# A change to a kernel

A Trainium2 kernel in raw Bass. Each change is traced through the code before it is run; then its result is given, and at the end why.

## The inputs

From the reference program:

~~~python
kernel_name = 'mk_macaron_d1_jaxref_r4_d4a4eb'
~~~

The reference program's inputs, by name, type and shape:

~~~text
L0_attn_x: float32 [2, 2048, 256]
L0_attn_norm_w: float32 [256]
L0_attn_W_in: float32 [1024, 256]
L0_attn_conv_w: float32 [512, 1, 4]
L0_attn_conv_b: float32 [512]
L0_attn_W_dt: float32 [512, 512]
L0_attn_b_dt: float32 [512]
L0_attn_W_B: float32 [16, 512]
L0_attn_W_C: float32 [16, 512]
L0_attn_A_log: float32 [512, 16]
L0_attn_D_param: float32 [512]
L0_attn_W_out: float32 [256, 512]
L0_attn_residual_scale: float32 []
L0_ffn_w1: float32 [1024, 256]
L0_ffn_b1: float32 [1024]
L0_ffn_w2: float32 [256, 1024]
L0_ffn_b2: float32 [256]
~~~

## The kernel

This version passes the check below. Parts that the changes do not touch are left out, as marked.

~~~python
from contextlib import ExitStack
import concourse.bass as bass
from concourse import mybir
F32 = mybir.dt.float32
ALU = mybir.AluOpType
ACT = mybir.ActivationFunctionType
P = 128
B, L, D = 2, 2048, 256
E = 512
N = 16
H = 1024
TAPS = 4
KD, KE, KH = D // P, E // P, H // P
TT = 256
TILES = L // TT
G = B * TT // P
COLS = B * TT
S = 10
W = S + 1
ROWS = KE * B * N
CB = 12
CT = CB * S
BLOCKS = -(-L // S)
PAIRS_BODY = 12
BODY = 2 * CB
TURNS = BLOCKS // BODY
TAIL = -(-(BLOCKS - TURNS * BODY) // 2) * 2
CHUNKS = 2 * TURNS + -(-TAIL // CB)
LP = ((CHUNKS + 1) * CB + 1) * S + 8
HALF = CT // 2
SPLIT = G // 2
DT_MID, DT_HALF = (0.1 + 0.001) / 2, (0.1 - 0.001) / 2
A_HALF = 5.0
DTA_HALF = 8.0
SHARP = 0.5
CLAMP = 20.0
BUFS = 2
FIRST = 1
# ... lines 39 to 46 left out
    def __init__(self, eng, sem, per, turn):
        self.eng, self.sem, self.base, self.n, self.per = eng, sem, turn * per + FIRST, 0, per
    def add(self, ins):
        self.n += 1
        ins.then_inc(self.sem, 1)
    def sync(self):
        self.eng.wait_ge(self.sem, self.base + self.n)
    def done(self):
        assert self.n == self.per, (self.n, self.per)
def hold(eng, settled, sem, value):
    if not isinstance(value, int):
        value = eng.to_reg(value)
        eng.wait_ge(*settled)
    eng.wait_ge(sem, value)
class FfnWeights:
    def __init__(self, nc, ctx, dram, tag):
        def sb(name, shape):
            return ctx.enter_context(nc.sbuf_tensor(f"{tag}_{name}", shape, F32))
        def sem(name):
            return ctx.enter_context(nc.semaphore(f"{tag}_{name}"))
        self.dram = dram
        self.s1 = sb("s1", [P, KD, H])
        self.s2 = sb("s2", [P, KH, D])
        self.a1 = sb("a1", [P, KH])
        self.b1 = sb("b1", [P, KH])
        self.a2 = sb("a2", [P, D])
        self.b2 = sb("b2", [P, D])
        self.ident = sb("ident", [P, P])
        self.ones = sb("ones", [P, P])
        self.mhalf = sb("mhalf", [P, G])
        self.w1_in = sem("w1_in")
        self.w2_in = sem("w2_in")
        self.loaded = sem("w_loaded")
        self.abs1 = sem("w_abs1")
        self.abs2 = sem("w_abs2")
        self.sum2 = sem("w_sum2")
        self.signs = sem("w_signs")
        self.consts = sem("w_consts")
        self.filled = sem("w_filled")
        self.ready = sem("w_ready")
    def load(self, sp, w1n):
        d = self.dram
        sp.dma_start(self.s2[:], d["w2T"].rearrange("(k p) d -> p k d", p=P)).then_inc(self.w2_in, 16)
        sp.dma_start(w1n[:], d["w1"].rearrange("(m p) k -> p m k", p=P)).then_inc(self.w1_in, 16)
        sp.dma_start(self.s1[:], d["w1T"].rearrange("(k p) h -> p k h", p=P)).then_inc(self.loaded, 16)
        sp.dma_start(self.b1[:], d["b1"]).then_inc(self.loaded, 16)
        sp.dma_start(self.b2[:], d["b2"].broadcast_to([P, D])).then_inc(self.loaded, 16)
    def on_act(self, act, w1n, w2abs):
        act.wait_ge(self.w2_in, 16)
        act.activation(w2abs[:], self.s2[:], ACT.Abs).then_inc(self.abs2, 1)
        act.wait_ge(self.w1_in, 16)
        for m in range(KH):
            act.activation(w1n[:, m, :], w1n[:, m, :], ACT.Abs,
                           accum_out=self.a1[:, m:m + 1]).then_inc(self.abs1, 1)
        act.wait_ge(self.loaded, 48)
        act.activation(self.s1[:], self.s1[:], ACT.Sign).then_inc(self.signs, 1)
        act.wait_ge(self.abs2, 1)
        act.activation(self.s2[:], self.s2[:], ACT.Sign).then_inc(self.signs, 1)
    def on_pool(self, pool):
        pool.memset(self.ident[:], 0.0).then_inc(self.filled, 1)
        pool.memset(self.ones[:], 1.0).then_inc(self.filled, 1)
        pool.memset(self.mhalf[:], -0.5).then_inc(self.filled, 1)
        pool.wait_ge(self.filled, 3)
        pool.affine_select(out=self.ident[:], in_=self.ident[:], compare_op=ALU.not_equal, fill=1.0,
                           base=0, pattern=[[-1, P]], channel_multiplier=1).then_inc(self.consts, 1)
    def on_pe(self, pe, w2abs, psum):
        pe.wait_ge(self.consts, 1)
        pe.wait_ge(self.abs2, 1)
        for k in range(KH):
            mm = pe.matmul(psum, self.ones[:], w2abs[:, k, :], start=(k == 0), stop=(k == KH - 1))
        mm.then_inc(self.sum2, 1)
    def on_dve(self, dve, psum):
        dve.wait_ge(self.abs1, KH)
        dve.wait_ge(self.loaded, 48)
        dve.tensor_scalar(self.a1[:], self.a1[:], 1.0 / D, None, ALU.mult).then_inc(self.ready, 1)
        dve.tensor_scalar(self.b2[:], self.b2[:], 0.5, None, ALU.mult).then_inc(self.ready, 1)
        dve.wait_ge(self.sum2, 1)
        dve.tensor_scalar(self.a2[:], psum, 0.5 / H, None, ALU.mult).then_inc(self.ready, 1)
        dve.wait_ge(self.ready, 3)
class RowNorm:
    STEPS = 3 * G + 1 - G
    def __init__(self, nc, ctx, tag, eps, mhalf, consts):
        self.st = ctx.enter_context(nc.sbuf_tensor(f"{tag}_st", [P, G, 6], F32))
        self.mv = ctx.enter_context(nc.sbuf_tensor(f"{tag}_mv", [P, G, 2], F32))
        self.ve = ctx.enter_context(nc.sbuf_tensor(f"{tag}_ve", [P, G], F32))
        self.rs = ctx.enter_context(nc.sbuf_tensor(f"{tag}_rs", [P, G], F32))
        self.var_ready = ctx.enter_context(nc.semaphore(f"{tag}_var_ready"))
        self.rstd_ready = ctx.enter_context(nc.semaphore(f"{tag}_rstd_ready"))
        self.eps, self.mhalf, self.consts = eps, mhalf, consts
    def stats(self, dve, ch, src, i):
        for g in range(G):
            ch.add(dve.bn_stats(self.st[:, g, :], src[:, g, :]))
        hold(dve, (self.consts, 1), ch.sem, ch.base + ch.n)
        for g in range(G):
            ch.add(dve.bn_aggr(self.mv[:, g, :], self.st[:, g, :]))
        ch.sync()
        dve.tensor_scalar(self.ve[:], self.mv[:, :, 1], self.eps, None, ALU.add).then_inc(self.var_ready, 1)
    def on_pool(self, pool, i):
        pool.wait_ge(self.var_ready, i + 1)
        pool.tensor_tensor(self.rs[:], self.ve[:], self.mhalf, ALU.pow).then_inc(self.rstd_ready, 1)
    def apply(self, dve, src, dst, i, done):
        dve.wait_ge(self.rstd_ready, i + 1)
        for g in range(G):
            dve.tensor_scalar(dst[:, g, :], src[:, g, :], self.mv[:, g, 0:1], self.rs[:, g:g + 1],
                              ALU.subtract, ALU.mult).then_inc(done, 1)
class Ffn:
    DVE_STEPS = 2 * G
    def __init__(self, nc, ctx, tag, w, psT, psM, psO):
        def sb(name, shape):
            return ctx.enter_context(nc.sbuf_tensor(f"{tag}_{name}", shape, F32))
        def sem(name):
            return ctx.enter_context(nc.semaphore(f"{tag}_{name}"))
        self.w, self.psT, self.psM, self.psO = w, psT, psM, psO
        self.xn = sb("xn", [P, G, D])
        self.xb = sb("xb", [P, G, D])
        self.xT = sb("xT", [P, KD, COLS])
        self.g = sb("g", [P, KH, COLS])
        self.norm = RowNorm(nc, ctx, f"{tag}_ln", 1e-5, w.mhalf[:], w.consts)
        self.chain = sem("dve_chain")
        self.kept = sem("kept")
        self.xn_ready = sem("xn_ready")
        self.xb_ready = sem("xb_ready")
        self.turned = sem("turned")
        self.xT_ready = sem("xT_ready")
        self.up_done = sem("up_done")
        self.gelu_done = sem("gelu_done")
        self.down_done = sem("down_done")
        self.scaled = sem("scaled")
        self.dst_ready = sem("dst_ready")
    def primed(self):
        return [self.turned, self.down_done, self.scaled, self.chain, self.xn_ready, self.kept,
                self.dst_ready]
    def dve_in(self, dve, src, i):
        ch = Chain(dve, self.chain, self.DVE_STEPS, i)
        self.norm.stats(dve, ch, src, i)
        dve.wait_ge(self.turned, FIRST + i * KD)
        self.norm.apply(dve, src, self.xn, i, self.xn_ready)
    def dve_keep(self, dve, src, i):
        dve.tensor_tensor(self.xb[:], src[:], self.w.b2[:].unsqueeze(1).broadcast_to([P, G, D]),
                          ALU.add).then_inc(self.kept, 1)
    def pe_in(self, pe, i):
        pe.wait_ge(self.xn_ready, FIRST + i * G + G)
        for k in range(KD):
            for g in range(G):
                mm = pe.transpose(self.psT[:, k, g * P:(g + 1) * P], self.xn[:, g, k * P:(k + 1) * P],
                                  self.w.ident[:])
            mm.then_inc(self.turned, 1)
    def act_in(self, act, i):
        for k in range(KD):
            act.wait_ge(self.turned, FIRST + i * KD + k + 1)
            act.activation(self.xT[:, k, :], self.psT[:, k, :], ACT.Copy).then_inc(self.xT_ready, 1)
    def pe_up(self, pe, i):
        pe.wait_ge(self.xT_ready, i * KD + KD)
        for m in range(KH):
            if m >= 2:
                pe.wait_ge(self.gelu_done, i * KH + m - 1)
            for k in range(KD):
                mm = pe.matmul(self.psM[:, m % 2, :], self.w.s1[:, k, m * P:(m + 1) * P], self.xT[:, k, :],
                               start=(k == 0), stop=(k == KD - 1))
            mm.then_inc(self.up_done, 1)
    def act_up(self, act, i):
        for m in range(KH):
            act.wait_ge(self.up_done, i * KH + m + 1)
            if m == 0:
                act.wait_ge(self.down_done, FIRST + i)
            act.activation(self.g[:, m, :], self.psM[:, m % 2, :], ACT.Gelu, bias=self.w.b1[:, m:m + 1],
                           scale=self.w.a1[:, m:m + 1]).then_inc(self.gelu_done, 1)
    def pe_down(self, pe, i, g0=0, g1=G):
        if g0 == 0:
            pe.wait_ge(self.gelu_done, i * KH + KH)
            pe.wait_ge(self.scaled, FIRST + i)
        for g in range(g0, g1):
            for k in range(KH):
                mm = pe.matmul(self.psO[:, g, :], self.g[:, k, g * P:(g + 1) * P], self.w.s2[:, k, :],
                               start=(k == 0), stop=(k == KH - 1))
        if g1 == G:
            mm.then_inc(self.down_done, 1)
    def dve_out(self, dve, dst, i):
        dve.wait_ge(self.down_done, FIRST + i + 1)
        dve.tensor_tensor(dst[:], self.psO[:], self.w.a2[:].unsqueeze(1).broadcast_to([P, G, D]),
                          ALU.mult).then_inc(self.scaled, 1)
        dve.wait_ge(self.scaled, FIRST + i + 1)
        dve.wait_ge(self.kept, FIRST + i + 1)
        dve.tensor_tensor(dst[:], dst[:], self.xb[:], ALU.add).then_inc(self.dst_ready, 1)
def pre_stage(nc, dram):
    with ExitStack() as ctx:
        def sb(name, shape):
            return ctx.enter_context(nc.sbuf_tensor(name, shape, F32))
        def sem(name):
            return ctx.enter_context(nc.semaphore(name))
        psT = ctx.enter_context(nc.psum_tensor("p_psT", [P, KD, COLS], F32))
        psM = ctx.enter_context(nc.psum_tensor("p_psM", [P, 2, COLS], F32))
        psB = ctx.enter_context(nc.psum_tensor("p_psB", [P, 2, COLS], F32))
        psO = ctx.enter_context(nc.psum_tensor("p_psO", [P, G, D], F32))
        w = FfnWeights(nc, ctx, dram, "fa")
        ffn = Ffn(nc, ctx, "fa", w, psT, psM, psO)
        ln2 = RowNorm(nc, ctx, "ln2", 1e-5, w.mhalf[:], w.consts)
        win = sb("win", [P, KD, 2 * E])
        wdt = sb("wdt", [P, KE, E])
        wbc = sb("wbc", [P, KE, 2 * N])
        convw = sb("convw", [P, KE, TAPS])
        convb = sb("convb", [P, KE])
        bdt = sb("bdt", [P, KE])
        normw = sb("normw", [P, KD])
        dtbias = sb("dtbias", [P, 1])
        xt = sb("xt", [P, G, D])
# ... lines 253 to 259 left out
        rr = sb("rr", [P, G])
        zT = sb("zT", [P, KD, COLS])
        xbuf = sb("xbuf", [P, KE, B, TAPS - 1 + TT])
        sg = sb("sg", [P, KE, COLS])
        cv = sb("cv", [P, KE, COLS])
        xc = sb("xc", [P, KE, COLS])
        v = sb("v", [P, KE, COLS])
        e = sb("e", [P, KE, COLS])
        dt = sb("dt", [P, KE, COLS])
        u = sb("u", [P, KE, COLS])
        bcs = sb("bcs", [2 * N, COLS])
        w1n = u[:].rearrange("p a (c k) -> p (a c) k", k=D)
        w2abs = v[:].rearrange("p a (c k) -> p (a c) k", k=D)
        pad = cv
        p_loaded = sem("p_loaded")
        bias_set = sem("bias_set")
        padded = sem("padded")
        pad_zero = sem("pad_zero")
        x_in = sem("x_in")
        z_ready = sem("z_ready")
# ... lines 280 to 301 left out
        DVE_B = 2 * G + G + (TAPS - 1) * KE + 1
        ACT_B = 2
        NP = 2 * KE + KE + 1
        def steps(i):
            return bass.ds(i * TT, TT)
        with nc.Block() as block:
            @block.sync
            def _(sp):
                def load_x(i):
                    hold(sp, (w.loaded, 48), ffn.xn_ready, FIRST + i * G)
                    hold(sp, (w.loaded, 48), ffn.kept, FIRST + i)
                    for b in range(B):
                        sp.dma_start(xt[:, 2 * b:2 * b + 2, :],
                                     dram["x"][b, steps(i), :].rearrange("(h p) d -> p h d", p=P)
                                     ).then_inc(x_in, 16)
                w.load(sp, w1n)
                load_x(0)
                for dst, src in ((win[:], dram["winT"].rearrange("(k p) m -> p k m", p=P)),
                                 (wdt[:], dram["wdtT"].rearrange("(k p) m -> p k m", p=P)),
                                 (wbc[:], dram["wbcT"].rearrange("(k p) m -> p k m", p=P)),
                                 (convw[:], dram["convw"]), (convb[:], dram["convb"]),
                                 (bdt[:], dram["bdt"]), (normw[:], dram["normw"])):
                    sp.dma_start(dst, src).then_inc(p_loaded, 16)
                sp.wait_ge(pad_zero, 1)
                n = LP - L
                zero = pad[:].rearrange("p a c -> p (a c)")[:, 0:KE * B * n].rearrange("p (a c) -> p a c", c=n)
                sp.dma_start(dram["dt"][:, :, L:LP], zero).then_inc(padded, 16)
                sp.dma_start(dram["u"][:, :, L:LP], zero).then_inc(padded, 16)
                sp.dma_start(dram["bc"][:, :, L:LP], zero[0:2 * N, 0:B, :]).then_inc(padded, 16)
                def store(name, tile, done, i):
                    sp.dma_start(dram[name][:, :, steps(i)],
                                 tile.rearrange("p a (b t) -> p (a b) t", b=B)).then_inc(done, 16)
                def body(i, ahead):
                    if ahead == 2:
                        load_x(i + 2)
                    hold(sp, (w.loaded, 48), r_ready, FIRST + i + 1)
                    for b in range(B):
                        sp.dma_start(dram["r"][b, steps(i), :].rearrange("(h p) d -> p h d", p=P),
                                     r[:, 2 * b:2 * b + 2, :]).then_inc(r_out, 16)
                    hold(sp, (w.loaded, 48), proj_read, FIRST + i * NP + 2 * KE)
                    store("sg", sg[:], sg_out, i)
                    hold(sp, (w.loaded, 48), xc_ready, FIRST + i + 1)
                    store("xc", xc[:], xc_out, i)
                    hold(sp, (w.loaded, 48), proj_read, FIRST + i * NP + NP)
                    sp.dma_start(dram["bc"][:, :, steps(i)],
                                 bcs[:].rearrange("p (b t) -> p b t", b=B)).then_inc(bc_out, 16)
                    hold(sp, (w.loaded, 48), dt_ready, FIRST + i + 1)
                    store("dt", dt[:], dt_out, i)
                    hold(sp, (w.loaded, 48), u_ready, FIRST + i + 1)
                    store("u", u[:], u_out, i)
                load_x(1)
                with sp.Fori(0, TILES - 2) as i:
                    body(i, 2)
                body(TILES - 2, 1)
                body(TILES - 1, 0)
                sp.wait_ge(padded, 48)
                for s, n in ((r_out, 32), (sg_out, 16), (xc_out, 16), (bc_out, 16), (dt_out, 16), (u_out, 16)):
                    sp.wait_ge(s, FIRST + n * TILES)
            @block.gpsimd
            def _(pool):
                w.on_pool(pool)
                def body(i, ahead):
                    ln2.on_pool(pool, i)
                    pool.wait_ge(ms_ready, i + 1)
                    pool.tensor_tensor(rr[:], v2[:], w.mhalf[:], ALU.pow).then_inc(rms_ready, 1)
                    if ahead == 2:
                        ffn.norm.on_pool(pool, i + 2)
                ffn.norm.on_pool(pool, 0)
                ffn.norm.on_pool(pool, 1)
                with pool.Fori(0, TILES - 2) as i:
                    body(i, 2)
                body(TILES - 2, 1)
                body(TILES - 1, 0)
            @block.tensor
            def _(pe):
                w.on_pe(pe, w2abs, psO[:, 0, :])
                pe.wait_ge(w.signs, 2)
                pe.wait_ge(w.ready, 3)
                def body(i, ahead):
                    if ahead:
                        pe.wait_ge(zT_ready, FIRST + i * KD)
                        ffn.pe_in(pe, i + 1)
                        ffn.pe_up(pe, i + 1)
                    pe.wait_ge(zn_ready, i * G + G)
                    for k in range(KD):
                        for g in range(G):
                            mm = pe.transpose(psT[:, k, g * P:(g + 1) * P], zn[:, g, k * P:(k + 1) * P],
                                              w.ident[:])
                        mm.then_inc(z_turned, 1)
                    pe.wait_ge(zT_ready, FIRST + i * KD + KD)
                    for m in range(2 * KE):
                        pe.wait_ge(proj_read, FIRST + (i * NP + m - 1 if m >= 2 else i * NP))
                        for k in range(KD):
                            mm = pe.matmul(psB[:, m % 2, :], win[:, k, m * P:(m + 1) * P], zT[:, k, :],
                                           start=(k == 0), stop=(k == KD - 1))
                        mm.then_inc(proj_done, 1)
                    if ahead:
                        ffn.pe_down(pe, i + 1, 0, SPLIT)
                    pe.wait_ge(xc_ready, FIRST + i + 1)
                    for m in range(KE):
                        pe.wait_ge(proj_read, FIRST + i * NP + 2 * KE + m - 1)
                        for k in range(KE):
                            mm = pe.matmul(psB[:, m % 2, :], wdt[:, k, m * P:(m + 1) * P], xc[:, k, :],
                                           start=(k == 0), stop=(k == KE - 1))
                        mm.then_inc(proj_done, 1)
                    pe.wait_ge(proj_read, FIRST + i * NP + 3 * KE - 1)
                    for k in range(KE):
                        mm = pe.matmul(psB[0:2 * N, 0, :], wbc[:, k, :], xc[:, k, :],
                                       start=(k == 0), stop=(k == KE - 1))
                    mm.then_inc(proj_done, 1)
                    if ahead:
                        ffn.pe_down(pe, i + 1, SPLIT, G)
                ffn.pe_in(pe, 0)
                ffn.pe_up(pe, 0)
                ffn.pe_down(pe, 0)
                pe.wait_ge(p_loaded, 16 * 7)
                with pe.Fori(0, TILES - 2) as i:
                    body(i, 2)
                body(TILES - 2, 1)
                body(TILES - 1, 0)
            @block.scalar
            def _(act):
                w.on_act(act, w1n, w2abs)
                act.wait_ge(w.ready, 3)
                def body(i, ahead):
                    ch = Chain(act, act_chain, ACT_B, i)
                    if ahead:
                        ffn.act_up(act, i + 1)
                    for k in range(KD):
                        act.wait_ge(z_turned, FIRST + i * KD + k + 1)
                        act.activation(zT[:, k, :], psT[:, k, :], ACT.Copy,
                                       scale=normw[:, k:k + 1]).then_inc(zT_ready, 1)
                    act.wait_ge(halo_done, i + 1)
                    act.wait_ge(sg_out, FIRST + i * 16)
                    for m in range(2 * KE):
                        act.wait_ge(proj_done, i * NP + m + 1)
                        if m < KE:
                            act.activation(xbuf[:, m, :, TAPS - 1:], psB[:, m % 2, :].rearrange("p (b t) -> p b t", b=B),
                                           ACT.Copy).then_inc(proj_read, 1)
                        else:
                            act.activation(sg[:, m - KE, :], psB[:, m % 2, :], ACT.Silu).then_inc(proj_read, 1)
                    act.wait_ge(conv_done, i * KE + KE)
                    act.wait_ge(xc_out, FIRST + i * 16)
                    act.wait_ge(u_ready, FIRST + i)
                    act.activation(xc[:], cv[:], ACT.Silu).then_inc(xc_ready, 1)
                    for m in range(KE):
                        act.wait_ge(proj_done, i * NP + 2 * KE + m + 1)
                        act.activation(v[:, m, :], psB[:, m % 2, :], ACT.Identity,
                                       bias=bdt[:, m:m + 1]).then_inc(proj_read, 1)
                    act.wait_ge(proj_done, i * NP + NP)
                    act.wait_ge(bc_out, FIRST + i * 16)
                    act.activation(bcs[:], psB[0:2 * N, 0, :], ACT.Copy).then_inc(proj_read, 1)
                    act.wait_ge(proj_read, FIRST + i * NP + NP - 1)
                    act.wait_ge(dt_ready, FIRST + i)
                    ch.add(act.activation(e[:], v[:], ACT.Abs))
                    ch.sync()
                    ch.add(act.activation(e[:], e[:], ACT.Exp, scale=-1.0))
                    ch.sync()
                    act.activation(e[:], e[:], ACT.Ln, bias=w.ones[:, 0:1]).then_inc(l_ready, 1)
                    if ahead == 2:
                        ffn.act_in(act, i + 2)
                    act.wait_ge(sp_ready, i + 1)
                    act.activation(e[:], v[:], ACT.Tanh, scale=SHARP / (DT_HALF + 1e-8),
                                   bias=dtbias[:]).then_inc(th_ready, 1)
                    ch.done()
                ffn.act_in(act, 0)
                ffn.act_up(act, 0)
                ffn.act_in(act, 1)
                act.wait_ge(p_loaded, 16 * 7)
                act.wait_ge(bias_set, 1)
                with act.Fori(0, TILES - 2) as i:
                    body(i, 2)
                body(TILES - 2, 1)
                body(TILES - 1, 0)
            @block.vector
            def _(dve):
# ... lines 478 to 480 left out
                def feed(i):
                    dve.wait_ge(x_in, i * 32 + 32)
                    ffn.dve_in(dve, xt, i)
                def body(i, ahead):
                    ch = Chain(dve, dve_chain, DVE_B, i)
                    dve.wait_ge(ffn.dst_ready, FIRST + i + 1)
                    ln2.stats(dve, ch, x1, i)
                    ln2.apply(dve, x1, z, i, z_ready)
# ... lines 489 to 496 left out
                    dve.tensor_tensor(r[:], x1[:], z[:], ALU.add).then_inc(r_ready, 1)
                    dve.wait_ge(rms_ready, i + 1)
                    dve.wait_ge(z_turned, FIRST + i * KD)
                    for g in range(G):
                        dve.tensor_scalar(zn[:, g, :], z[:, g, :], rr[:, g:g + 1], None,
                                          ALU.mult).then_inc(zn_ready, 1)
                    dve.wait_ge(proj_read, FIRST + i * NP + KE)
                    dve.wait_ge(xc_ready, FIRST + i)
                    for tap in range(TAPS):
                        for c in range(KE):
                            out = cv[:, c, :].rearrange("p (b t) -> p b t", b=B)
                            src = xbuf[:, c, :, tap:tap + TT]
                            if tap == 0:
                                ins = dve.tensor_scalar(out, src, convw[:, c, 0:1], convb[:, c:c + 1],
                                                        ALU.mult, ALU.add)
                            else:
                                ins = dve.scalar_tensor_tensor(out=out, in0=src, scalar=convw[:, c, tap:tap + 1],
                                                               in1=out, op0=ALU.mult, op1=ALU.add)
                            if tap == TAPS - 1:
                                ins.then_inc(conv_done, 1)
                            else:
                                ch.add(ins)
                        if tap < TAPS - 1:
# ... lines 520 to 527 left out
                    dve.wait_ge(halo_done, i + 2)
                    if ahead:
                        if ahead == 2:
                            feed(i + 2)
                        dve.wait_ge(r_ready, FIRST + i + 1)
                        ffn.dve_out(dve, x1, i + 1)
                        if ahead == 2:
                            dve.wait_ge(ffn.dst_ready, FIRST + i + 2)
                            ffn.dve_keep(dve, xt, i + 2)
                    dve.wait_ge(l_ready, i + 1)
                    dve.scalar_tensor_tensor(out=v[:], in0=v[:], scalar=0.0, in1=e[:], op0=ALU.max,
                                             op1=ALU.add).then_inc(sp_ready, 1)
                    dve.wait_ge(th_ready, i + 1)
                    dve.wait_ge(dt_out, FIRST + i * 16)
                    dve.tensor_scalar(dt[:], e[:], DT_HALF / SHARP, DT_MID, ALU.mult, ALU.add).then_inc(dt_ready, 1)
                    dve.wait_ge(dt_ready, FIRST + i + 1)
                    dve.wait_ge(u_out, FIRST + i * 16)
                    dve.tensor_tensor(u[:], dt[:], xc[:], ALU.mult).then_inc(u_ready, 1)
                    ch.done()
                feed(0)
                w.on_dve(dve, psO[:, 0, :])
                ffn.dve_keep(dve, xt, 0)
                feed(1)
                ffn.dve_out(dve, x1, 0)
                dve.wait_ge(ffn.dst_ready, FIRST + 1)
                ffn.dve_keep(dve, xt, 1)
                dve.wait_ge(p_loaded, 16 * 7)
                dve.wait_ge(padded, 48)
                with dve.Fori(0, TILES - 2) as i:
                    body(i, 2)
                body(TILES - 2, 1)
                body(TILES - 1, 0)
NB = BLOCKS
UNITS = NB * B
PAIRS = -(-NB // 2)
NCH = KE * N
HB = CB // 2
HALVES = -(-NB // HB)
RING = 4
def scan_stage(nc, dram):
    with ExitStack() as ctx:
        def sb(name, shape):
            return ctx.enter_context(nc.sbuf_tensor(name, shape, F32))
        def sem(name):
            return ctx.enter_context(nc.semaphore(name))
# ... lines 573 to 590 left out
        psI = ctx.enter_context(nc.psum_tensor("psI", [P, 1024], F32))
        psQ = ctx.enter_context(nc.psum_tensor("psQ", [P, 512], F32))
        psY = ctx.enter_context(nc.psum_tensor("psY", [P, 2, 512], F32))
# ... lines 594 to 618 left out
        def state(m):
            return h[:, (m // B) % 2, m % B]
        def blocks_of(c):
            return min(CB, NB - c * CB)
        with nc.Block() as block:
# ... lines 624 to 683 left out
            def _(pool):
                pool.memset(ident[:], 0.0).then_inc(filled, 1)
                pool.memset(ones[:], 1.0 / CLAMP ** 2).then_inc(filled, 1)
                pool.memset(mhalf[:], -0.5).then_inc(filled, 1)
                pool.wait_ge(filled, 3)
                pool.affine_select(out=ident[:], in_=ident[:], compare_op=ALU.not_equal, fill=1.0,
                                   base=0, pattern=[[-1, P]], channel_multiplier=1).then_inc(consts, 1)
                def norm(m):
                    b = m % B
                    pool.wait_ge(q_copied, m + 1)
                    pool.tensor_scalar(qs[:, b:b + 1], nq[:, b:b + 1], 3.0e38, 1.0, ALU.min,
                                       ALU.max).then_inc(q_held, 1)
                    if m >= B:
                        pool.wait_ge(carry_ready, m - B + 1)
                    pool.wait_ge(q_held, m + 1)
                    pool.tensor_tensor(rc[:, b:b + 1], qs[:, b:b + 1], mhalf[:], ALU.pow).then_inc(norm_ready, 1)
                def read(m):
                    j, b = m // B, m % B
                    pl = j // 2
                    pool.wait_ge(h_ready, m + B + 1)
                    if b == 0 and j % 2 == 0 and pl >= 2:
                        pool.wait_ge(y_summed, pl - 1)
                    pool.tensor_tensor(
                        hc[:, pl % 2, :, j % 2 * S:(j % 2 + 1) * S]
                        .rearrange("p (c b n) e -> p c b n e", c=KE, b=B)[:, :, b],
                        state(m)[:, :, 0:S].rearrange("p (c n) e -> p c n e", c=KE),
                        bc[j % RING][:, 1, b].unsqueeze(1).broadcast_to([P, KE, N, S]),
                        ALU.mult).then_inc(hc_ready, 1)
                for m in range(B):
                    norm(m)
                for m in range(UNITS):
                    read(m)
                    if m + B < UNITS:
                        norm(m + B)
            @block.tensor
            def _(pe):
                pe.wait_ge(consts, 1)
                def total(m):
                    b = m % B
                    pe.wait_ge(sq_ready, m + 1)
                    if m >= 1:
                        pe.wait_ge(q_copied, m)
                    pe.matmul(psQ[:, b:b + 1], ones[:], ss[:, b:b + 1], start=True, stop=True).then_inc(sum_ready, 1)
                def readout(p, n0, n1):
                    if n0 == 0:
                        pe.wait_ge(hc_ready, min((p + 1) * 2 * B, UNITS))
                        if p >= 2:
                            pe.wait_ge(y_copied, p - 1)
                    wide = 2 * S if 2 * p + 1 < NB else S
                    for n in range(n0, n1):
                        rhs = hc[:, p % 2].rearrange("p (c n) t -> p c n t", n=N)[:, :, n, 0:wide]
                        mm = pe.matmul(psY[:, p % 2, 0:KE * B * wide], ident[:], rhs,
                                       start=(n == 0), stop=(n == N - 1))
                    if n1 == N:
                        mm.then_inc(y_summed, 1)
                for m in range(B):
                    total(m)
                for m in range(UNITS):
                    if m + B < UNITS:
                        total(m + B)
                    p, quarter = (m - 4) // 4, m % 4
                    if p >= 0:
                        readout(p, quarter * 4, quarter * 4 + 4)
                for p in range((UNITS - 4) // 4, PAIRS):
                    n0 = (UNITS % 4) * 4 if p == (UNITS - 4) // 4 else 0
                    readout(p, n0, N)
            @block.scalar
            def _(act):
# ... lines 752 to 763 left out
                def copy_q(m):
                    b = m % B
                    act.wait_ge(sum_ready, m + 1)
                    if m >= B:
                        act.wait_ge(q_held, m - B + 1)
                    act.activation(nq[:, b:b + 1], psQ[:, b:b + 1], ACT.Copy).then_inc(q_copied, 1)
                def tanhs(c, lo, hi):
                    nb = blocks_of(c)
# ... lines 772 to 784 left out
                def copy_y(p):
# ... lines 786 to 790 left out
                    act.activation(yc[:, c % 2, :, o:o + wide],
                                   psY[:, p % 2, 0:KE * B * wide].rearrange("p (c t) -> p c t", t=wide),
                                   ACT.Copy).then_inc(y_copied, 1)
                for m in range(B):
                    squares(m)
# ... lines 796 to 865 left out
def post_stage(nc, dram, out):
    with ExitStack() as ctx:
        def sb(name, shape):
            return ctx.enter_context(nc.sbuf_tensor(name, shape, F32))
        def sem(name):
            return ctx.enter_context(nc.semaphore(name))
        psT = ctx.enter_context(nc.psum_tensor("q_psT", [P, KD, COLS], F32))
        psM = ctx.enter_context(nc.psum_tensor("q_psM", [P, 2, COLS], F32))
        psX = ctx.enter_context(nc.psum_tensor("q_psX", [P, G, D], F32))
        psO = ctx.enter_context(nc.psum_tensor("q_psO", [P, G, D], F32))
        w = FfnWeights(nc, ctx, dram, "fb")
        ffn = Ffn(nc, ctx, "fb", w, psT, psM, psO)
        wout = sb("wout", [P, KE, D])
        dpar = sb("dpar", [P, KE])
        rscale = sb("rscale", [P, 1])
        ys = sb("ys", [P, KE, COLS])
        xc = sb("q_xc", [P, KE, COLS])
        sg = sb("q_sg", [P, KE, COLS])
        r = sb("q_r", [P, G, D])
        x2 = sb("x2", [P, G, D])
        res = sb("res", [P, G, D])
        w1n = sb("q_w1n", [P, KH, D])
        w2abs = sb("q_w2abs", [P, KH, D])
        q_loaded = sem("q_loaded")
        scale_steps = sem("scale_steps")
        y_in, xc_in, sg_in, r_in = (sem(n) for n in ("q_y_in", "q_xc_in", "q_sg_in", "q_r_in"))
        skip_added = sem("skip_added")
        gated = sem("gated")
        out_done = sem("out_done")
        x2_ready = sem("x2_ready")
        stored = sem("stored")
        prime(nc, ffn.primed() + [skip_added, gated, out_done, x2_ready, stored])
        def steps(i):
            return bass.ds(i * TT, TT)
        with nc.Block() as block:
            @block.sync
            def _(sp):
                sp.dma_start(wout[:], dram["woutT"].rearrange("(k p) m -> p k m", p=P)).then_inc(q_loaded, 16)
                sp.dma_start(dpar[:], dram["dpar"]).then_inc(q_loaded, 16)
                sp.dma_start(rscale[:], dram["rscale"].broadcast_to([P, 1])).then_inc(q_loaded, 16)
                def load(name, tile, done, i):
                    sp.dma_start(tile[:].rearrange("p a (b t) -> p (a b) t", b=B),
                                 dram[name][:, :, steps(i)]).then_inc(done, 16)
                def fetch(i):
                    hold(sp, (w.loaded, 48), skip_added, FIRST + i * KE)
                    load("xc", xc, xc_in, i)
                    hold(sp, (w.loaded, 48), gated, FIRST + i)
                    load("sg", sg, sg_in, i)
                    hold(sp, (w.loaded, 48), out_done, FIRST + i)
                    load("y", ys, y_in, i)
                    hold(sp, (w.loaded, 48), x2_ready, FIRST + i)
                    for b in range(B):
                        sp.dma_start(r[:, 2 * b:2 * b + 2, :],
                                     dram["r"][b, steps(i), :].rearrange("(h p) d -> p h d", p=P)).then_inc(r_in, 16)
                def store(i):
                    hold(sp, (w.loaded, 48), ffn.dst_ready, FIRST + i + 1)
                    for b in range(B):
                        sp.dma_start(out[b, steps(i), :].rearrange("(h p) d -> p h d", p=P),
                                     res[:, 2 * b:2 * b + 2, :]).then_inc(stored, 16)
                fetch(0)
                w.load(sp, w1n)
                fetch(1)
                with sp.Fori(0, TILES - 2) as i:
                    fetch(i + 2)
                    store(i)
                store(TILES - 2)
                store(TILES - 1)
                sp.wait_ge(stored, FIRST + 32 * TILES)
            @block.gpsimd
            def _(pool):
                w.on_pool(pool)
                with pool.Fori(0, TILES) as i:
                    ffn.norm.on_pool(pool, i)
            @block.tensor
            def _(pe):
                pe.wait_ge(q_loaded, 48)
                def project(i):
                    pe.wait_ge(gated, FIRST + i + 1)
                    pe.wait_ge(x2_ready, FIRST + i)
                    for g in range(G):
                        for k in range(KE):
                            mm = pe.matmul(psX[:, g, :], ys[:, k, g * P:(g + 1) * P], wout[:, k, :],
                                           start=(k == 0), stop=(k == KE - 1))
                    mm.then_inc(out_done, 1)
                def body(i, ahead):
                    ffn.pe_in(pe, i)
                    ffn.pe_up(pe, i)
                    if ahead:
                        project(i + 1)
                    ffn.pe_down(pe, i)
                project(0)
                w.on_pe(pe, w2abs, psO[:, 0, :])
                pe.wait_ge(w.signs, 2)
                pe.wait_ge(w.ready, 3)
                with pe.Fori(0, TILES - 1) as i:
                    body(i, True)
                body(TILES - 1, False)
            @block.scalar
            def _(act):
                act.wait_ge(q_loaded, 48)
                act.activation(rscale[:], rscale[:], ACT.Exp, scale=-1.0).then_inc(scale_steps, 1)
                w.on_act(act, w1n, w2abs)
                act.wait_ge(w.ready, 3)
                with act.Fori(0, TILES) as i:
                    ffn.act_in(act, i)
                    ffn.act_up(act, i)
            @block.vector
            def _(dve):
                dve.wait_ge(q_loaded, 48)
                dve.wait_ge(scale_steps, 1)
                dve.tensor_scalar(rscale[:], rscale[:], 1.0, None, ALU.add).then_inc(scale_steps, 1)
                dve.wait_ge(scale_steps, 2)
                dve.reciprocal(rscale[:], rscale[:]).then_inc(scale_steps, 1)
                dve.wait_ge(scale_steps, 3)
                dve.tensor_scalar(rscale[:], rscale[:], 0.5, None, ALU.mult).then_inc(scale_steps, 1)
                dve.wait_ge(scale_steps, 4)
                def gate(i):
                    dve.wait_ge(y_in, i * 16 + 16)
                    dve.wait_ge(xc_in, i * 16 + 16)
                    dve.wait_ge(sg_in, i * 16 + 16)
                    for k in range(KE):
                        dve.scalar_tensor_tensor(out=ys[:, k, :], in0=xc[:, k, :], scalar=dpar[:, k:k + 1],
                                                 in1=ys[:, k, :], op0=ALU.mult, op1=ALU.add).then_inc(skip_added, 1)
                    dve.wait_ge(skip_added, FIRST + i * KE + KE)
                    dve.tensor_tensor(ys[:], ys[:], sg[:], ALU.mult).then_inc(gated, 1)
                def residual(i):
                    dve.wait_ge(out_done, FIRST + i + 1)
                    dve.wait_ge(r_in, i * 32 + 32)
                    dve.wait_ge(ffn.kept, FIRST + i)
                    dve.scalar_tensor_tensor(out=x2[:], in0=psX[:], scalar=rscale[:], in1=r[:], op0=ALU.mult,
                                             op1=ALU.add).then_inc(x2_ready, 1)
                    dve.wait_ge(x2_ready, FIRST + i + 1)
                    ffn.dve_in(dve, x2, i)
                def body(i, ahead):
                    if ahead:
                        gate(i + 1)
                        residual(i + 1)
                    dve.wait_ge(stored, FIRST + i * 32)
                    ffn.dve_out(dve, res, i)
                    if ahead:
                        dve.wait_ge(ffn.dst_ready, FIRST + i + 1)
                        ffn.dve_keep(dve, x2, i + 1)
                gate(0)
                residual(0)
                w.on_dve(dve, psO[:, 0, :])
                ffn.dve_keep(dve, x2, 0)
                with dve.Fori(0, TILES - 1) as i:
                    body(i, True)
                body(TILES - 1, False)
def build(nc, dram, out):
    def scratch(name, shape):
        return nc.dram_tensor(f"scratch_{name}", shape, F32, kind="Internal").ap()
    dram = dict(dram)
    dram["dt"] = scratch("dt", (P, KE * B, LP))
    dram["u"] = scratch("u", (P, KE * B, LP))
    dram["xc"] = scratch("xc", (P, KE * B, L))
    dram["sg"] = scratch("sg", (P, KE * B, L))
    dram["y"] = scratch("y", (P, KE * B, LP))
    dram["bc"] = scratch("bc", (2 * N, B, LP))
# ... lines 1025 to 1029 left out
def kernel(L0_attn_x, L0_attn_norm_w, L0_attn_W_in, L0_attn_conv_w, L0_attn_conv_b, L0_attn_W_dt, L0_attn_b_dt,
# ... lines 1031 to 1035 left out
    def a(x):
        return np.asarray(x)
    def cols(x, k):
        x = a(x).reshape(k, P, -1)
        return x.transpose(1, 0, 2).reshape(P, -1)
# ... lines 1041 to 1052 left out
    for name, x in ins.items():
        x = np.ascontiguousarray(x)
        arrays[f"in_{name}"] = x
        dram[name] = nc.dram_tensor(f"in_{name}", x.shape, mybir.dt.from_np(x.dtype), kind="ExternalInput").ap()
    out = nc.dram_tensor("out_y", (B, L, D), F32, kind="ExternalOutput").ap()
# ... lines 1058 to 1061 left out
~~~

## The check

Each version is built for the chip and then run in the instruction-level simulator with its race detector on. The run must end, and the outputs must be finite and agree with the reference within bounds. A version can fail by a data race, a semaphore race, a deadlock, NaN or inf, wrong values, a read of memory that it has not written, or a refusal by the build. The simulator fills memory that was never written with NaN and refuses most reads of bytes that still belong to an earlier tile. The race detector takes semaphore waits and drains, with what follows from them, as order. Queue order serves between TensorE's matmuls and transposes, except in the row-tile case below; on another engine it does not order a compute instruction's write after an earlier compute instruction's read, whatever the distance. It also counts as data races, when nothing orders them, two engines on one PSUM bank and 32-partition quadrant, reads included; two matmuls from different row tiles of one tiling mode into one bank and quadrant; and two Pool instructions in which different Q7 cores both read or both write the same 16 partitions, the cores being counted from each operand's start partition. A wait on an engine's compute instruction covers its earlier compute instructions. Most reads of SBUF or PSUM bytes last written under another tensor's name are refused, padding included.

## Change 1, to the kernel above

~~~diff
--- before.py
+++ after.py
@@ -2,6 +2,7 @@
 import concourse.bass as bass
 from concourse import mybir
 F32 = mybir.dt.float32
+F32R = mybir.dt.float32r
 ALU = mybir.AluOpType
 ACT = mybir.ActivationFunctionType
 P = 128
@@ -60,13 +61,13 @@
     eng.wait_ge(sem, value)
 class FfnWeights:
     def __init__(self, nc, ctx, dram, tag):
-        def sb(name, shape):
-            return ctx.enter_context(nc.sbuf_tensor(f"{tag}_{name}", shape, F32))
+        def sb(name, shape, dtype=F32):
+            return ctx.enter_context(nc.sbuf_tensor(f"{tag}_{name}", shape, dtype))
         def sem(name):
             return ctx.enter_context(nc.semaphore(f"{tag}_{name}"))
         self.dram = dram
-        self.s1 = sb("s1", [P, KD, H])
-        self.s2 = sb("s2", [P, KH, D])
+        self.s1 = sb("s1", [P, KD, H], F32R)
+        self.s2 = sb("s2", [P, KH, D], F32R)
         self.a1 = sb("a1", [P, KH])
         self.b1 = sb("b1", [P, KH])
         self.a2 = sb("a2", [P, D])
@@ -84,24 +85,23 @@
         self.consts = sem("w_consts")
         self.filled = sem("w_filled")
         self.ready = sem("w_ready")
-    def load(self, sp, w1n):
+    def load(self, sp, w1n, raw1, raw2):
         d = self.dram
-        sp.dma_start(self.s2[:], d["w2T"].rearrange("(k p) d -> p k d", p=P)).then_inc(self.w2_in, 16)
+        sp.dma_start(raw2, d["w2T"].rearrange("(k p) d -> p k d", p=P)).then_inc(self.w2_in, 16)
         sp.dma_start(w1n[:], d["w1"].rearrange("(m p) k -> p m k", p=P)).then_inc(self.w1_in, 16)
-        sp.dma_start(self.s1[:], d["w1T"].rearrange("(k p) h -> p k h", p=P)).then_inc(self.loaded, 16)
+        sp.dma_start(raw1, d["w1T"].rearrange("(k p) h -> p k h", p=P)).then_inc(self.loaded, 16)
         sp.dma_start(self.b1[:], d["b1"]).then_inc(self.loaded, 16)
         sp.dma_start(self.b2[:], d["b2"].broadcast_to([P, D])).then_inc(self.loaded, 16)
-    def on_act(self, act, w1n, w2abs):
+    def on_act(self, act, w1n, w2abs, raw1, raw2):
         act.wait_ge(self.w2_in, 16)
-        act.activation(w2abs[:], self.s2[:], ACT.Abs).then_inc(self.abs2, 1)
+        act.activation(w2abs[:], raw2, ACT.Abs).then_inc(self.abs2, 1)
         act.wait_ge(self.w1_in, 16)
         for m in range(KH):
             act.activation(w1n[:, m, :], w1n[:, m, :], ACT.Abs,
                            accum_out=self.a1[:, m:m + 1]).then_inc(self.abs1, 1)
         act.wait_ge(self.loaded, 48)
-        act.activation(self.s1[:], self.s1[:], ACT.Sign).then_inc(self.signs, 1)
-        act.wait_ge(self.abs2, 1)
-        act.activation(self.s2[:], self.s2[:], ACT.Sign).then_inc(self.signs, 1)
+        act.activation(self.s1[:], raw1, ACT.Sign).then_inc(self.signs, 1)
+        act.activation(self.s2[:], raw2, ACT.Sign).then_inc(self.signs, 1)
     def on_pool(self, pool):
         pool.memset(self.ident[:], 0.0).then_inc(self.filled, 1)
         pool.memset(self.ones[:], 1.0).then_inc(self.filled, 1)
@@ -152,15 +152,16 @@
 class Ffn:
     DVE_STEPS = 2 * G
     def __init__(self, nc, ctx, tag, w, psT, psM, psO):
-        def sb(name, shape):
-            return ctx.enter_context(nc.sbuf_tensor(f"{tag}_{name}", shape, F32))
+        def sb(name, shape, dtype=F32):
+            return ctx.enter_context(nc.sbuf_tensor(f"{tag}_{name}", shape, dtype))
         def sem(name):
             return ctx.enter_context(nc.semaphore(f"{tag}_{name}"))
         self.w, self.psT, self.psM, self.psO = w, psT, psM, psO
         self.xn = sb("xn", [P, G, D])
         self.xb = sb("xb", [P, G, D])
-        self.xT = sb("xT", [P, KD, COLS])
-        self.g = sb("g", [P, KH, COLS])
+        self.xT = sb("xT", [P, 2, KD, COLS], F32R)
+        self.gf = sb("gf", [P, KH, COLS])
+        self.g = sb("g", [P, 2, KH, COLS], F32R)
         self.norm = RowNorm(nc, ctx, f"{tag}_ln", 1e-5, w.mhalf[:], w.consts)
         self.chain = sem("dve_chain")
         self.kept = sem("kept")
@@ -168,6 +169,8 @@
         self.xb_ready = sem("xb_ready")
         self.turned = sem("turned")
         self.xT_ready = sem("xT_ready")
+        self.xl_ready = sem("xl_ready")
+        self.g_split = sem("g_split")
         self.up_done = sem("up_done")
         self.gelu_done = sem("gelu_done")
         self.down_done = sem("down_done")
@@ -175,7 +178,7 @@
         self.dst_ready = sem("dst_ready")
     def primed(self):
         return [self.turned, self.down_done, self.scaled, self.chain, self.xn_ready, self.kept,
-                self.dst_ready]
+                self.dst_ready, self.g_split]
     def dve_in(self, dve, src, i):
         ch = Chain(dve, self.chain, self.DVE_STEPS, i)
         self.norm.stats(dve, ch, src, i)
@@ -194,31 +197,50 @@
     def act_in(self, act, i):
         for k in range(KD):
             act.wait_ge(self.turned, FIRST + i * KD + k + 1)
-            act.activation(self.xT[:, k, :], self.psT[:, k, :], ACT.Copy).then_inc(self.xT_ready, 1)
+            act.activation(self.xT[:, 0, k, :], self.psT[:, k, :], ACT.Copy).then_inc(self.xT_ready, 1)
+    def dve_split_x(self, dve, i):
+        for k in range(KD):
+            dve.wait_ge(self.xT_ready, i * KD + k + 1)
+            dve.tensor_tensor(self.xT[:, 1, k, :], self.psT[:, k, :], self.xT[:, 0, k, :].bitcast(F32),
+                              ALU.subtract).then_inc(self.xl_ready, 1)
     def pe_up(self, pe, i):
         pe.wait_ge(self.xT_ready, i * KD + KD)
+        pe.wait_ge(self.xl_ready, i * KD + KD)
         for m in range(KH):
             if m >= 2:
                 pe.wait_ge(self.gelu_done, i * KH + m - 1)
             for k in range(KD):
-                mm = pe.matmul(self.psM[:, m % 2, :], self.w.s1[:, k, m * P:(m + 1) * P], self.xT[:, k, :],
-                               start=(k == 0), stop=(k == KD - 1))
+                for half in range(2):
+                    mm = pe.matmul(self.psM[:, m % 2, :], self.w.s1[:, k, m * P:(m + 1) * P],
+                                   self.xT[:, half, k, :], start=(k == 0 and half == 0),
+                                   stop=(k == KD - 1 and half == 1))
             mm.then_inc(self.up_done, 1)
     def act_up(self, act, i):
         for m in range(KH):
             act.wait_ge(self.up_done, i * KH + m + 1)
             if m == 0:
-                act.wait_ge(self.down_done, FIRST + i)
-            act.activation(self.g[:, m, :], self.psM[:, m % 2, :], ACT.Gelu, bias=self.w.b1[:, m:m + 1],
+                act.wait_ge(self.g_split, FIRST + i * 2 * KH)
+            act.activation(self.gf[:, m, :], self.psM[:, m % 2, :], ACT.Gelu, bias=self.w.b1[:, m:m + 1],
                            scale=self.w.a1[:, m:m + 1]).then_inc(self.gelu_done, 1)
+    def dve_split_g(self, dve, i):
+        dve.wait_ge(self.down_done, FIRST + i)
+        for m in range(KH + 1):
+            if m < KH:
+                dve.wait_ge(self.gelu_done, i * KH + m + 1)
+                dve.tensor_copy(self.g[:, 0, m, :], self.gf[:, m, :]).then_inc(self.g_split, 1)
+            if m >= 1:
+                dve.wait_ge(self.g_split, FIRST + i * 2 * KH + max(1, 2 * (m - 1)))
+                dve.tensor_tensor(self.g[:, 1, m - 1, :], self.gf[:, m - 1, :], self.g[:, 0, m - 1, :].bitcast(F32),
+                                  ALU.subtract).then_inc(self.g_split, 1)
     def pe_down(self, pe, i, g0=0, g1=G):
         if g0 == 0:
-            pe.wait_ge(self.gelu_done, i * KH + KH)
+            pe.wait_ge(self.g_split, FIRST + (i + 1) * 2 * KH)
             pe.wait_ge(self.scaled, FIRST + i)
         for g in range(g0, g1):
             for k in range(KH):
-                mm = pe.matmul(self.psO[:, g, :], self.g[:, k, g * P:(g + 1) * P], self.w.s2[:, k, :],
-                               start=(k == 0), stop=(k == KH - 1))
+                for half in range(2):
+                    mm = pe.matmul(self.psO[:, g, :], self.g[:, half, k, g * P:(g + 1) * P], self.w.s2[:, k, :],
+                                   start=(k == 0 and half == 0), stop=(k == KH - 1 and half == 1))
         if g1 == G:
             mm.then_inc(self.down_done, 1)
     def dve_out(self, dve, dst, i):
@@ -270,6 +292,8 @@
         bcs = sb("bcs", [2 * N, COLS])
         w1n = u[:].rearrange("p a (c k) -> p (a c) k", k=D)
         w2abs = v[:].rearrange("p a (c k) -> p (a c) k", k=D)
+        raw1 = sg[:].rearrange("p a c -> p (a c)").rearrange("p (k h) -> p k h", k=KD)
+        raw2 = e[:].rearrange("p a (c k) -> p (a c) k", k=D)
         pad = cv
         p_loaded = sem("p_loaded")
         bias_set = sem("bias_set")
@@ -314,7 +338,7 @@
                         sp.dma_start(xt[:, 2 * b:2 * b + 2, :],
                                      dram["x"][b, steps(i), :].rearrange("(h p) d -> p h d", p=P)
                                      ).then_inc(x_in, 16)
-                w.load(sp, w1n)
+                w.load(sp, w1n, raw1, raw2)
                 load_x(0)
                 for dst, src in ((win[:], dram["winT"].rearrange("(k p) m -> p k m", p=P)),
                                  (wdt[:], dram["wdtT"].rearrange("(k p) m -> p k m", p=P)),
@@ -421,7 +445,7 @@
                 body(TILES - 1, 0)
             @block.scalar
             def _(act):
-                w.on_act(act, w1n, w2abs)
+                w.on_act(act, w1n, w2abs, raw1, raw2)
                 act.wait_ge(w.ready, 3)
                 def body(i, ahead):
                     ch = Chain(act, act_chain, ACT_B, i)
@@ -500,6 +524,8 @@
                     for g in range(G):
                         dve.tensor_scalar(zn[:, g, :], z[:, g, :], rr[:, g:g + 1], None,
                                           ALU.mult).then_inc(zn_ready, 1)
+                    if ahead:
+                        ffn.dve_split_g(dve, i + 1)
                     dve.wait_ge(proj_read, FIRST + i * NP + KE)
                     dve.wait_ge(xc_ready, FIRST + i)
                     for tap in range(TAPS):
@@ -537,6 +563,8 @@
                     dve.wait_ge(l_ready, i + 1)
                     dve.scalar_tensor_tensor(out=v[:], in0=v[:], scalar=0.0, in1=e[:], op0=ALU.max,
                                              op1=ALU.add).then_inc(sp_ready, 1)
+                    if ahead == 2:
+                        ffn.dve_split_x(dve, i + 2)
                     dve.wait_ge(th_ready, i + 1)
                     dve.wait_ge(dt_out, FIRST + i * 16)
                     dve.tensor_scalar(dt[:], e[:], DT_HALF / SHARP, DT_MID, ALU.mult, ALU.add).then_inc(dt_ready, 1)
@@ -547,10 +575,13 @@
                 feed(0)
                 w.on_dve(dve, psO[:, 0, :])
                 ffn.dve_keep(dve, xt, 0)
+                ffn.dve_split_x(dve, 0)
                 feed(1)
+                ffn.dve_split_g(dve, 0)
                 ffn.dve_out(dve, x1, 0)
                 dve.wait_ge(ffn.dst_ready, FIRST + 1)
                 ffn.dve_keep(dve, xt, 1)
+                ffn.dve_split_x(dve, 1)
                 dve.wait_ge(p_loaded, 16 * 7)
                 dve.wait_ge(padded, 48)
                 with dve.Fori(0, TILES - 2) as i:
@@ -886,6 +917,8 @@
         res = sb("res", [P, G, D])
         w1n = sb("q_w1n", [P, KH, D])
         w2abs = sb("q_w2abs", [P, KH, D])
+        raw1 = sb("q_raw1", [P, KD, H])[:]
+        raw2 = sb("q_raw2", [P, KH, D])[:]
         q_loaded = sem("q_loaded")
         scale_steps = sem("scale_steps")
         y_in, xc_in, sg_in, r_in = (sem(n) for n in ("q_y_in", "q_xc_in", "q_sg_in", "q_r_in"))
@@ -923,7 +956,7 @@
                         sp.dma_start(out[b, steps(i), :].rearrange("(h p) d -> p h d", p=P),
                                      res[:, 2 * b:2 * b + 2, :]).then_inc(stored, 16)
                 fetch(0)
-                w.load(sp, w1n)
+                w.load(sp, w1n, raw1, raw2)
                 fetch(1)
                 with sp.Fori(0, TILES - 2) as i:
                     fetch(i + 2)
@@ -964,7 +997,7 @@
             def _(act):
                 act.wait_ge(q_loaded, 48)
                 act.activation(rscale[:], rscale[:], ACT.Exp, scale=-1.0).then_inc(scale_steps, 1)
-                w.on_act(act, w1n, w2abs)
+                w.on_act(act, w1n, w2abs, raw1, raw2)
                 act.wait_ge(w.ready, 3)
                 with act.Fori(0, TILES) as i:
                     ffn.act_in(act, i)
@@ -997,8 +1030,11 @@
                     dve.wait_ge(x2_ready, FIRST + i + 1)
                     ffn.dve_in(dve, x2, i)
                 def body(i, ahead):
+                    ffn.dve_split_x(dve, i)
                     if ahead:
                         gate(i + 1)
+                    ffn.dve_split_g(dve, i)
+                    if ahead:
                         residual(i + 1)
                     dve.wait_ge(stored, FIRST + i * 32)
                     ffn.dve_out(dve, res, i)
~~~

### Trace

1. Hunks in order.
- `F32R` is added, and the two `sb` helpers take a dtype.
- `s1` and `s2` become F32R. Raw weights go to `raw1` and `raw2`; `on_act` loses its `abs2` wait.
- `xT` becomes [P,2,KD,COLS] F32R, `gf` is a new F32 tile, and `g` becomes [P,2,KH,COLS] F32R.
- New semaphores are `xl_ready` (not primed) and `g_split` (primed).
- `act_in` writes half 0, and `dve_split_x` writes half 1 from `psT`. `pe_up` waits `xl_ready` and runs four matmuls per m.
- `act_up` writes `gf` and waits `g_split` in place of `down_done`. `dve_split_g` is new; `pe_down` waits `g_split` and runs 16 matmuls per g.
- `pre_stage` makes `raw1` from `sg` and `raw2` from `e`. `post_stage` allocates both.
- The DVE streams of both stages gain the split calls.

2. Weight load. `raw1` is `sg`, 4*512 = 2048 words, viewed [2,1024]. `raw2` is `e`, 2048 words, viewed [8,256]. Each is a view of its own tensor, so the name of the bytes does not change, and the DMA is F32 to F32 with no cast.
The Abs of `raw2` follows `w2_in` 16, and Sign of `raw1` follows `loaded` 48. The lost `abs2` wait guarded the in-place Sign of `s2`; Sign now only reads `raw2`, so two reads remain and the wait guards nothing.
Can a later ACT write of `sg` or `e` pass the Sign reads? ACT queue order does not count for that. But ACT in `act_in(0)` waits `turned`, which PE raises after `pe.wait_ge(w.signs, 2)`. Both Signs are therefore complete before body 0 writes `sg` or `e`. Lines 478 to 480 on DVE are left out and may write some tile; no claim is made about them.

3. Operand legality. Each matmul has F32R on both sides: `s1` with `xT`, and `g` with `s2`. Those bytes are written by ACT or DVE with an F32R output. Transposes stay F32 with `ident`. Outputs are 512 or 256 fp32 columns, one bank at most.
`dve_split_x` has one PSUM input (`psT`) and one SBUF input; the Trainium skill's PSUM page allows a VectorE instruction at most one tensor input from PSUM, so this is legal. The low half is full minus high, an exact small difference, and the signs are exact, so the sum of the two products restores nearly fp32 accuracy. The skill does not say how float32r rounds; if writes round as the dtype says, the values hold.

4. Start/stop flags. In `pe_up`, start is at k=0, half=0 and stop at k=1, half=1, giving one group of four on bank m%2. In `pe_down`, start is at k=0, half=0 and stop at k=7, half=1. `psO` [P,4,256] holds two g per bank, but the groups run one after another on disjoint columns, so no open group loses its bits.

5. `psT` readers. `psT` is two banks, one per k. ACT copies bank 0 and raises `xT_ready`; DVE then reads bank 0 while ACT reads bank 1 and PE has finished bank 0. DVE reads bank 1 only after ACT's second copy. Can PE write `psT` while DVE still reads it? In `pre_stage`, after `pe_in(i+1)` comes `pe_up(i+1)`, which waits `xl_ready` at (i+1)*2+2, before the z transposes. For i=0 the value is 4, from `dve_split_x(1)`. ACT's zT read follows those transposes. In `post_stage`, `pe_in(i+1)` also follows `pe_up(i)`. No overlap on a bank is left.

6. `xT` reuse. `act_in(i+2)` overwrites half 0 after `act_up(i+1)` has waited the last `up_done`, so PE's reads are over. DVE's earlier read of half 0 ends before `pe_up`'s `xl_ready` wait, which precedes `turned` for the next tile. DVE writes half 1 after the new `xT_ready`, which carries the same `up_done`.

7. `dve_split_g` by hand, base B = FIRST + 16i. m=0: copy0 gives B+1. m=1: copy1 gives B+2, wait B+1 covers copy0, sub0 gives B+3. m=2: copy2 gives B+4, wait B+2 covers copy1, sub1 gives B+5. m=4: copy4 gives B+8, wait B+6 covers copy3. m=8: no copy, wait B+14 covers copy7, sub7 gives B+16. All increments after the priming come from DVE, which the skill's TensorE page calls strict FIFO, so no foreign increment can satisfy one of these waits. `pe_down(i)` waits FIRST+(i+1)*16 = B+16, exactly the last subtract.

8. `gf` and `g` reuse. `act_up(i)` at m=0 waits FIRST+16i, all subtracts of tile i-1, so `gf` is free; for i=0 the primed 1 satisfies it. `prime` and the priming lines of `pre_stage` are left out; `post_stage` visibly passes `ffn.primed()`. `g` is overwritten after `down_done` FIRST+i, which is `pe_down(i-1)` complete. DVE's own earlier read of half 0 is ordered through PE's wait on `g_split` and that `down_done`. ACT no longer writes `g`, so its removed wait leaves no exposed access: its later `zT` and `xc` writes are ordered by earlier `proj_done` waits.

9. Pre-stage prologue for deadlock. DVE: feed(0), on_dve, keep(0), split_x(0), feed(1), split_g(0), dve_out(0), keep(1), split_x(1). split_x(0) needs `act_in(0)`, which needs `pe_in(0)`, which needs feed(0). feed(1) needs x tile 1, released by xn tile 0 and keep(0), and `turned` FIRST+2. split_g(0) needs gelu from `pe_up(0)`, released by split_x(0). `pe_down(0)` then runs. split_x(1) needs `act_in(1)`, fed by `pe_in(1)` in PE body 0, whose xn came from feed(1) and whose `p_loaded` does not depend on this point of DVE. It advances.

10. Pre-stage middle trip, i=3. DVE split_g(4) follows zn(3); gelu(4) needs `pe_up(4)`, whose xl(4) came in DVE body 2. PE z transposes need zn(3), already issued before the split. dve_out(4) comes later and needs `pe_down(4)`. split_x(5) waits `act_in(5)`, which needs `pe_in(5)` at the head of PE body 4; xn(5) came from feed(5) in DVE body 3, and PE body 3 needs only scaled for tile 3 and split_g(4). ACT performs `act_in(5)` before its `sp_ready` wait, and DVE reaches Tanh's consumer after it. No cycle. Last `ahead == 2` trip i=5: split_x(7) is fed by PE body 6, which has `ahead` 1 and still calls `pe_in(7)`. Body 7 splits nothing, and none is due.

11. Post stage. gate(i+1) needs loads held by `out_done` for tile i, which is past. PE runs project(i+1) after pe_up(i), then waits split_g(i), issued before residual(i+1) waits project(i+1). Last body 7: split_x(7), split_g(7), dve_out(7). It ends.

12. Space. Pre-stage visible tiles: weights about 19 KiB, Ffn 64, projections 16.5, seven 8 KiB tiles 56, others about 18, in all about 174 KiB. Lines 253 to 259 are left out; `x1`, `z`, `r`, `zn` at 4 KiB each would bring about 190 against some 208. An exact total cannot be formed. Post stage is about 155 KiB.

13. Weighing. No certain or possible fault was found. The riskiest access is the DVE read of `psT`, closed by `pe.wait_ge(self.xl_ready, i * KD + KD)`; next is the reuse of `g`, closed by `dve.wait_ge(self.down_done, FIRST + i)`. What remains is unseen space and float32r rounding. The forecast is a pass.

Verdict before the run: it passes the check (chance of passing: 82 in 100).

### Result

The version passed the check. It also gave the right result on a Trainium2 chip.

## Why change 1 passed

A near version deadlocked:

~~~text
DeadlockException: Deadlock detected!
simulate(): machine quiescent with 11 timeline(s) still parked — deadlock:
  Core 0: DVE waits for an instruction of its own.
  The program has branches, so an instruction said to be still to come may never run.
  Core 0: DVE is stuck at I-1254 (TensorTensor, kernel.py:233): fa_g_split (Sem119) is 16 and must be >= 17. DVE I-1254 (TensorTensor, kernel.py:233) would add 1, but DVE is stuck at it; 32 more instructions would add to it.
[cut]
~~~

From that version to this one:

~~~diff
--- before.py
+++ after.py
@@ -230,5 +230,5 @@
                 dve.tensor_copy(self.g[:, 0, m, :], self.gf[:, m, :]).then_inc(self.g_split, 1)
             if m >= 1:
-                dve.wait_ge(self.g_split, FIRST + i * 2 * KH + (2 * m if m == KH else 2 * m - 1))
+                dve.wait_ge(self.g_split, FIRST + i * 2 * KH + max(1, 2 * (m - 1)))
                 dve.tensor_tensor(self.g[:, 1, m - 1, :], self.gf[:, m - 1, :], self.g[:, 0, m - 1, :].bitcast(F32),
                                   ALU.subtract).then_inc(self.g_split, 1)
~~~

The place nearest to failure is the self-wait in `dve_split_g`. Take B = FIRST + 16i. Before the subtract of turn m, DVE has issued m+1 copies (8 when m = 8) and m−1 subtracts. That is 2m increments of `g_split` for m from 1 to 7, but only 15 at m = 8, because there is no ninth copy. A wait on the engine's own queue must therefore ask for no more than that count, and for enough to cover the copy it reads.

Copy 0 gives B+1 and copy j gives B+2j, so the subtract of tile m−1 needs `max(1, 2 * (m - 1))`. At m = 8 this is B+14, which copy 7 gives.

The near version asked for `2 * m` at `m == KH`, hence B+16. With i = 0 and FIRST = 1 that is 17, while the issued work reaches 16. The message says exactly this: `fa_g_split` is 16, must be >= 17, and the TensorTensor stuck there is what would add the missing 1. Its 32 further instructions fit the two later copies of the split, in the loop body and in `body(TILES - 2, 1)`, 16 each.

The rule comes from the code's counts and the message. The pass was seen in the simulator and on a chip; no chip run of the near version is shown.

The trace in hindsight. The forecast was right, and step 7 decided it: its recount to B+16, with B+14 covering copy 7, is the count the near version missed.

Step 10 is false in "PE body 3 needs only scaled for tile 3 and split_g(4)": that body also waits `zn_ready`, `zT_ready`, `proj_read` and `xc_ready`, and the last needs DVE's convolution after the split. Its no-cycle finding still holds, since DVE issues zn(3) and that convolution, on which these waits rest, before split_x(5).

Step 13 ranked the `psT` read first, away from the self-wait.

Step 8 rested on the unseen priming, step 2 on lines left out, step 12 on tiles not printed, and step 3 on an assumed float32r rounding. The result settles priming, space, and rounding within the check's bounds.

To carry over. When an engine waits on a semaphore that only its own instructions raise, count the increments issued before each wait, above all in the loop's last turn where one producer drops out. The value must cover the producer read and never include the waiting instruction.
